# A change to a kernel

A Trainium2 kernel in raw Bass. Each change is traced through the code before it is run; then its result is given, and at the end why.

## The inputs

From the reference program:

~~~python
kernel_name = 'mk_prb_d2_jaxref_r8_069a81'
~~~

The reference program's inputs, by name, type and shape:

~~~text
L0_attn_x: float32 [1, 2048, 128]
L0_attn_Wq: float32 [128, 128]
L0_attn_Wk: float32 [128, 128]
L0_attn_Wv: float32 [128, 128]
L0_attn_Wo: float32 [128, 128]
L0_attn_bo: float32 [128]
L0_ffn_Wqkv: float32 [6, 128, 3072]
L0_ffn_q_scale: float32 [6, 64]
L0_ffn_k_scale: float32 [6, 64]
L0_ffn_Wo: float32 [6, 1024, 128]
L0_ffn_ln_g: float32 [6, 128]
L0_ffn_ln_b: float32 [6, 128]
L0_ffn_W1: float32 [6, 128, 682]
L0_ffn_b1: float32 [6, 682]
L0_ffn_W2: float32 [6, 341, 128]
L0_ffn_b2: float32 [6, 128]
L1_attn_theta_log: float32 [64]
L1_attn_nu_log: float32 [64]
L1_attn_gamma_log: float32 [64]
L1_attn_B_re: float32 [64, 128]
L1_attn_B_im: float32 [64, 128]
L1_attn_C_re: float32 [128, 64]
L1_attn_C_im: float32 [128, 64]
L1_attn_D: float32 [128]
L1_ffn_fast_b: float32 [16, 16]
L1_ffn_w_fc: float32 [512, 128]
L1_ffn_w_proj: float32 [128, 512]
L1_ffn_u: float32 [512, 16]
L1_ffn_v: float32 [16, 128]
L1_ffn_gate: float32 []
~~~

## The kernel

This version passes the check below. Parts that the changes do not touch are left out, as marked.

~~~python
from contextlib import ExitStack
import concourse.bass as bass
import numpy as np
from concourse import mybir
F32 = mybir.dt.float32
BF16 = mybir.dt.bfloat16
F32R = mybir.dt.float32r
I32 = mybir.dt.int32
HI_BITS = -4096
ALU = mybir.AluOpType
ACT = mybir.ActivationFunctionType
AX = mybir.AxisListType
P = 128
T = 2048
D = 128
NT = T // P
NG = 4
GT = T // NG
BANK = 512
DEPTH = 6
HEADS = 16
DH = 64
WIN = 32
INNER = HEADS * DH
FF = int(D * 4 * 2 / 3)
FCH = [(c * P, min(P, FF - c * P)) for c in range(-(-FF // P))]
PAD = WIN
XW = PAD + T + P + 1
UT = 4
UNITS = NT * UT
BODY = 8
WCH = 2 * INNER // BANK
LAG = 5
CREDIT = 8
MASKED = -1.0e30
LN_EPS = 1e-5
ROUND = 12582912.0
FH = 512
FC = FH // P
NPAR = 3 + 2 * len(FCH)
def flat(ap):
    return ap.rearrange("p a b -> p (a b)")
def program(nc, a, out):
    ctx = ExitStack()
    with ctx:
        def sb(name, shape, dt=F32):
            return ctx.enter_context(nc.sbuf_tensor(name, shape, dt))
        def sem(name):
            return ctx.enter_context(nc.semaphore(name))
        PS = ctx.enter_context(nc.psum_tensor("PS", [P, 8, BANK], F32))
        XT = sb("XT", [P, T])
        XN = sb("XN", [P, T])
# ... lines 53 to 107 left out
def stage_norm_input(nc, a, m):
    PS, XT, XN, X0, X1 = m["PS"], m["XT"], m["XN"], m["X0"], m["X1"]
    with ExitStack() as ctx:
        def sb(name, shape, dt=F32):
            return ctx.enter_context(nc.sbuf_tensor(name, shape, dt))
        def sem(name):
            return ctx.enter_context(nc.semaphore(name))
# ... lines 115 to 118 left out
        mean_done = sem("mean_done")
        centred = sem("centred")
        squared = sem("squared")
        var_done = sem("var_done")
# ... lines 123 to 152 left out
        def _(pool):
            pool.memset(m["mean_w"][:, :], 1.0 / D).then_inc(m["const_ready"], 1)
            pool.memset(m["eps_c"][:, :], LN_EPS).then_inc(m["const_ready"], 1)
            pool.memset(X0[:, :], 0.0).then_inc(m["const_ready"], 1)
            pool.memset(X1[:, :], 0.0).then_inc(m["const_ready"], 1)
# ... lines 158 to 174 left out
        def _(act):
# ... lines 176 to 178 left out
            for g in range(NG):
                act.wait_ge(centred, g + 1)
                act.activation(sqr[:, g * GT:(g + 1) * GT], XN[:, g * GT:(g + 1) * GT], ACT.Square)\
                   .then_inc(squared, 1)
            def upper_w(c):
                act.wait_ge(m["w_cut_ready"], c + 1)
                act.activation(m["w_hi"][:, c * BANK:(c + 1) * BANK], m["w_cut"][c % 2][:, :].bitcast(F32), ACT.Copy)\
                   .then_inc(m["w_hi_ready"], 1)
# ... lines 187 to 202 left out
        def _(dve):
            dve.wait_ge(m["loaded_const"], 16)
            dve.tensor_copy(m["ident_bf"][:, :], m["ident"][:, :]).then_inc(m["ident_ready"], 1)
            for g in range(NG):
                dve.wait_ge(mean_done, g + 1)
                dve.tensor_tensor(XN[:, g * GT:(g + 1) * GT], XT[:, g * GT:(g + 1) * GT], PS[:, 4 + g, :],
                                  ALU.subtract).then_inc(centred, 1)
            def layernorm():
                dve.wait_ge(m["const_ready"], 4)
                for g in range(NG):
                    cols = slice(g * GT, (g + 1) * GT)
                    dve.wait_ge(rstd_ready, 1 + g // 2)
                    dve.tensor_tensor(XN[:, cols], XN[:, cols], sqr[:, cols], ALU.mult).then_inc(xn_ready, 1)
                for g in range(NG):
                    cols = slice(g * GT, (g + 1) * GT)
                    dve.wait_ge(xn_ready, g + 1)
                    dve.tensor_copy(X0[0:64, PAD + g * GT:PAD + (g + 1) * GT], XN[0:64, cols]).then_inc(x0_set, 1)
# ... lines 220 to 231 left out
def stage_mixed_attention(nc, a, m):
    PS, XT, XN, maskf, bmask = m["PS"], m["XT"], m["XN"], m["a_maskf"], m["a_bmask"]
    LH, E = 4, 8
    LW = LH * E
    GW = D - LW
    GH = GW // E
    BLK = 64
    PA = PS[:, 0, :]
    PB = PS[0:LW, 1, :]
    SCO = PS[:, 2:4, :].rearrange("p b n -> p (b n)").rearrange("p (h n) -> p h n", h=LH)
    PTB = PS[:, 4:6, :].rearrange("p b n -> p (b n)")
    QF = PS[0:GW, 6, 0:P]
    CT = PS[:, 6, P:2 * P]
    OG = PS[:, 6, 2 * P:2 * P + GW]
    OL = PS[:, 6, 2 * P + GW:2 * P + GW + LH * (E + 1)].rearrange("p (h e) -> p h e", h=LH)
    CX = PS[0:GW, 7, 0:GW + 1]
    with ExitStack() as ctx:
        def sb(name, shape, dt=F32):
            return ctx.enter_context(nc.sbuf_tensor(name, shape, dt))
        def sem(name):
            return ctx.enter_context(nc.semaphore(name))
# ... lines 253 to 290 left out
        S = sems
        block = ctx.enter_context(nc.Block())
        TB = 4
        def n_(b, j):
            return b * TB + (CREDIT + j + 1)
        def n2(b, j, i):
            return b * (2 * TB) + (CREDIT + 2 * j + i + 1)
        def credit(eng, names):
            for n in names:
                eng.sem_inc(sems[n], CREDIT)
        def tiles(eng, slot):
            for k in range(TB):
                slot(0, k, lambda lag, k=k: k >= lag)
            with eng.Fori(1, NT // TB) as b:
                for k in range(TB):
                    slot(b, k, lambda lag: True)
            for k in range(3):
                slot(NT // TB, k, lambda lag, k=k: k < lag)
        @block.tensor
        def _(pe):
            def slot(b, k, on_):
# ... lines 312 to 340 left out
                def scores(hs):
                    j = k - 1
                    first = isinstance(b, int) and b == 0 and j == 0
                    for h in hs:
                        pe.matmul(SCO[:, h, :], m["ident_bf"][:, :], mask[:, 0 if first else 1, :],
                                  start=(h % 2 == 0), stop=False, skip_group_check=True)
                    for h in hs:
                        for c in range(2):
                            last = pe.matmul(SCO[:, h, c * P:(c + 1) * P], qz[j % 2][:, h, :],
                                             kt[(j - 1 + c) % 4][:, :], start=False, stop=True,
                                             skip_group_check=True)
                    return last
                def linear(i):
                    j = k - 1
                    rows = slice(BLK * i, BLK * i + BLK)
                    pe.wait_ge(S["dve_cn"], n2(b, j, i) - 1)
                    pe.matmul(OG[rows, :], qft[j % 2][:, rows], cn[i][:, :], start=True, stop=True)
                    pe.wait_ge(S["dve_kf"], n_(b, j))
                    pe.wait_ge(S["act_vx"], n_(b, j))
                    pe.matmul(CX, kf[j % 2][rows, :], vx[j % 2][rows, :], start=True, stop=True)\
                      .then_inc(S["pe_cx"], 1)
# ... lines 362 to 393 left out
            def slot(b, k, on_):
                n = n_(b, k)
                i = k % 2
                if on_(0):
                    act.wait_ge(S["pe_proj"], n)
                    act.wait_ge(S["pool_qd"], n - 2)
                    act.wait_ge(S["pool_kp"], n - 2)
                    act.wait_ge(S["act_ke"], n - 2)
                    act.activation(qk[i][:, :], PA[:, 0:2 * D], ACT.Copy).then_inc(S["act_qk"], 1)
                    act.wait_ge(S["pe_sc"], n - 2)
                    act.activation(kt[k % 4][:, :], PA[0:LW, 3 * D:4 * D], ACT.Copy).then_inc(S["act_kt"], 1)
                    act.activation(qz[i][:, :, :].rearrange("p h n -> p (h n)"), PB, ACT.Copy)\
                       .then_inc(S["act_qz"], 1)
                    act.wait_ge(S["pe_cx"], n2(b, k - 2, 1))
                    act.activation(vx[i][:, 0:GW], PA[:, 2 * D + LW:3 * D], ACT.Copy).then_inc(S["act_vx"], 1)
                    act.wait_ge(S["pe_pv"], n - 3)
                    act.activation(vl[k % 4][:, :, 0:E],
                                   PA[:, 2 * D:2 * D + LW].rearrange("p (h e) -> p h e", h=LH), ACT.Copy)\
                       .then_inc(S["act_vl"], 1)
                if on_(3):
                    act.wait_ge(S["pe_ct"], n_(b, k - 3))
                if on_(1):
                    j = k - 1
                    act.wait_ge(S["pe_qft"], n_(b, j))
                    act.wait_ge(S["pe_cx"], n2(b, j - 2, 1))
                    act.activation(qft[j % 2][:, :], QF, ACT.Copy).then_inc(S["act_qfe"], 1)
                if on_(3):
                    act.wait_ge(S["pe_out"], n_(b, k - 3) - 1)
                    act.activation(oct_[:, :], CT, ACT.Copy).then_inc(S["act_cte"], 1)
                if on_(2):
                    j = k - 2
                    act.wait_ge(S["pe_pt"], n_(b, j))
                    act.wait_ge(S["pe_pv"], n_(b, j) - 1)
                    act.activation(pt[:, :], PTB, ACT.Copy).then_inc(S["act_pte"], 1)
                if on_(0):
                    act.wait_ge(S["act_qk"], n)
                    act.wait_ge(S["dve_kf"], n - 2)
                    act.activation(ke[i][:, :], qk[i][:, D + LW:2 * D], ACT.Exp).then_inc(S["act_ke"], 1)
                    act.wait_ge(S["pool_qd"], n)
                    act.wait_ge(S["pool_qf"], n - 2)
                    act.activation(qe[i][:, :], qd[i][:, :], ACT.Exp).then_inc(S["act_qe"], 1)
                if on_(1):
                    j = k - 1
                    act.wait_ge(S["dve_sm"], n_(b, j))
                    act.wait_ge(S["pe_pt"], n_(b, j) - 2)
                    act.activation(pr[j % 2][:, :, :], sm[:, :, :], ACT.Exp, scale=float(E) ** -0.5)\
                       .then_inc(S["act_ex"], 1)
# ... lines 441 to 444 left out
        def _(dve):
            def heads(x, n=GH):
                return x.rearrange("p (h e) -> p h e", h=n)
            def slot(b, k, on_):
# ... lines 449 to 454 left out
                def context(j, i):
                    nb = n2(b, j, i)
                    dve.wait_ge(S["pe_cx"], nb)
                    dve.wait_ge(S["dve_cn"], nb - 1)
                    dve.tensor_tensor(cx[:, :], CX, cx[:, :], ALU.add).then_inc(S["dve_cxa"], 1)
                    dve.wait_ge(S["dve_cxa"], nb)
                    dve.tensor_scalar(cd[:, :], cx[:, GW:GW + 1], 1e-6, None, ALU.add).then_inc(S["dve_cda"], 1)
                    dve.wait_ge(S["dve_cda"], nb)
                    dve.reciprocal(cr[:, :], cd[:, :]).then_inc(S["dve_cra"], 1)
                    dve.wait_ge(S["dve_cra"], nb)
                    dve.scalar_tensor_tensor(out=cn[(i + 1) % 2][:, :], in0=cx[:, 0:GW], scalar=cr[:, 0:1],
                                             in1=bmask[:, :], op0=ALU.mult, op1=ALU.mult).then_inc(S["dve_cn"], 1)
# ... lines 467 to 506 left out
                if on_(3):
                    j = k - 3
                    cols = bass.ds(b * (TB * P) + j * P, P)
                    dve.scalar_tensor_tensor(out=XT[:, cols], in0=CT, scalar=m["a_bo"][:, 0:1], in1=XT[:, cols],
                                             op0=ALU.add, op1=ALU.add).then_inc(S["dve_xt"], 1)
# ... lines 512 to 522 left out
        def _(pool):
            def heads(x):
                return x.rearrange("p (h e) -> p h e", h=GH)
            def slot(b, k, on_):
                n = n_(b, k)
                i = k % 2
                if on_(0):
                    pool.wait_ge(S["pe_proj"], n - 2)
                    pool.tensor_tensor(xs[i][:, :], XN[:, bass.ds(b * (TB * P) + k * P, P)],
                                       ones[:, 0:1].to_broadcast([P, P]), ALU.mult).then_inc(S["pool_xs"], 1)
                if on_(1):
                    j = k - 1
                    pool.wait_ge(S["dve_qi"], n - 1)
                    pool.wait_ge(S["act_qe"], n - 1)
                    pool.wait_ge(S["pe_qft"], n - 3)
                    pool.tensor_tensor(heads(qf[j % 2][:, :]), heads(qe[j % 2][:, :]),
                                       qi[j % 2][:, :].unsqueeze(2).to_broadcast([P, GH, E]), ALU.mult)\
                        .then_inc(S["pool_qf"], 1)
                if on_(0):
                    pool.wait_ge(S["act_qk"], n)
                    pool.wait_ge(S["dve_qm"], n)
                    pool.wait_ge(S["act_qe"], n - 2)
                    pool.wait_ge(S["dve_kf"], n - 2)
                    pool.tensor_tensor(heads(qd[i][:, :]), heads(qk[i][:, LW:D]),
                                       qm[i][:, :].unsqueeze(2).to_broadcast([P, GH, E]), ALU.subtract)\
                        .then_inc(S["pool_qd"], 1)
                    pool.tensor_scalar(kp[i][:, :], qk[i][:, D + LW:2 * D], 0.0, None, ALU.max)\
                        .then_inc(S["pool_kp"], 1)
# ... lines 551 to 566 left out
def stage_layers(nc, a, m):
    PS, X0, X1 = m["PS"], m["X0"], m["X1"]
# ... lines 569 to 574 left out
    QK = [PS[:, 0, :], PS[:, 1, :]]
    VB = PS[:, 2, :]
    TR = PS[:, 3, :]
    PO = PS[:, 4, :]
    SO = PS[:, 5:7, :]
    SC, OC, OE = 0, 2 * 2 * WIN, DH + 1
    AC = PS[:, 7, 0:P]
    LN = BANK - P
    MU, VA, RB = PS[:, 5, LN:BANK], PS[:, 6, LN:LN + 1], PS[:, 5, LN:BANK]
    MU_E, VA_E, RB_E = PS[:, 7, LN:BANK], PS[:, 7, LN:LN + 1], PS[:, 7, LN:BANK]
    with ExitStack() as ctx:
        def sb(name, shape, dt=F32):
            return ctx.enter_context(nc.sbuf_tensor(name, shape, dt))
        def sem(name):
            return ctx.enter_context(nc.semaphore(name))
# ... lines 590 to 625 left out
        scale_step, scale_ready, tern_step = sem("scale_step"), sem("scale_ready"), sem("tern_step")
        ready = sem("ready")
        unit_sems = {n: sem("u_" + n) for n in (
            "qk_done", "v_done", "tr_done", "pv_done", "s_done", "wo_done", "po_done",
            "sq_ready", "v_ready", "qkt_ready", "po_ready", "p_ready",
            "ss_ready", "qn_ready", "cm_ready", "qr_ready", "ri_ready", "on_ready", "mx_ready", "sm_ready",
            "kp_ready", "sg_ready", "rn_ready", "rs_ready")}
        S = unit_sems
        x_cut_ready, x_hi_ready, x_lo_ready = (sem(n) for n in ("x_cut_ready", "x_hi_ready", "x_lo_ready"))
        x_staged, tab_ready, lay_ready, x1_ready = (sem(n) for n in ("x_staged", "tab_ready", "lay_ready", "x1_ready"))
        mean_done, centred, squared, var_done, var_ready, rstd_ready, spread, scaled, xn_ready = (
            sem(n) for n in ("f_mean_done", "f_centred", "f_squared", "f_var_done", "f_var_ready", "f_rstd_ready",
                             "f_spread", "f_scaled", "f_xn_ready"))
        ha_done, hg_done, gl_ready, h_ready, mo_done, x0_ready = (
            sem(n) for n in ("ha_done", "hg_done", "gl_ready", "h_ready", "mo_done", "x0_ready"))
        block = ctx.enter_context(nc.Block())
        def n_unit(l, b, j):
            return l * UNITS + b * BODY + (CREDIT + j + 1)
        def n_po(l, b, k):
            return l * (UNITS + 1) + b * BODY + (CREDIT + k - 3 + 1)
        def n_tile(l, b, t):
            return l * (NT + 1) + b * 2 + (t + 1)
        def n_x1(l, b, t):
            return l * (2 * NT) + b * 4 + 2 * (t + 1)
        def n_ln(l, b, k):
            return l * NT + b * 2 + (CREDIT + k // UT - 1)
        def layer_slots(eng, slot, l, after=None):
            for b in range(2):
                for k in range(BODY):
                    if (b, k) != (0, 0):
                        slot(l, b, k, lambda lag, s=b * BODY + k: s >= lag)
            with eng.Fori(2, UNITS // BODY) as b:
                for k in range(BODY):
                    slot(l, b, k, lambda lag: True)
            for k in range(LAG):
                slot(l, UNITS // BODY, k, lambda lag, k=k: k < lag)
                if after is not None:
                    after(k)
        def first_slot(slot, l):
            slot(l, 0, 0, lambda lag: lag == 0)
        @block.sync
        def _(sp):
            def load_qkv(l):
                sp.dma_start(wqkv[:, :], a["L0_ffn_Wqkv"][bass.ds(l, 1), :, :].rearrange("o p n -> p (o n)"))\
                  .then_inc(loaded_qkv, 16)
            def load_wo(l):
                sp.dma_start(flat(wo[:, :, :]), a["l_wo"][bass.ds(l, 1), :, :].rearrange("o p n -> p (o n)"))\
                  .then_inc(loaded_wo, 16)
            def load_mlp(l):
                sp.dma_start(w1[:, :], a["L0_ffn_W1"][bass.ds(l, 1), :, :].rearrange("o p n -> p (o n)"))\
                  .then_inc(loaded_mlp, 16)
                sp.dma_start(flat(w2[:, :, :]), a["l_w2"][bass.ds(l, 1), :, :].rearrange("o p n -> p (o n)"))\
                  .then_inc(loaded_mlp, 16)
                sp.dma_start(par[:, :], a["l_par"][bass.ds(l, 1), :, :].rearrange("o p n -> p (o n)"))\
                  .then_inc(loaded_mlp, 16)
            with sp.Fori(0, DEPTH - 1) as l:
                sp.wait_ge(S["v_done"], n_unit(l, 0, UNITS - 1))
                load_qkv(l + 1)
                sp.wait_ge(S["wo_done"], n_unit(l, 0, UNITS - 1))
                load_wo(l + 1)
                sp.wait_ge(x0_ready, l * (2 * NG) + 2 * NG + CREDIT)
                load_mlp(l + 1)
        @block.tensor
        def _(pe):
            def mean(out_, cols):
                pe.matmul(out_, m["mean_w"][:, :], X1[:, cols], start=True, stop=True).then_inc(mean_done, 1)
            def variance(out_):
                pe.matmul(out_, sqt[:, :], m["mean_w"][:, 0:1], start=True, stop=True).then_inc(var_done, 1)
            def spread_out(out_):
                pe.matmul(out_, rl[:, 0:1].to_broadcast([P, P]), m["ident"][:, :], start=True, stop=True)\
                  .then_inc(spread, 1)
            def slot(l, b, k, on_):
# ... lines 698 to 704 left out
                    def heads_of(w):
                        return w[:, :].rearrange("p (s n) -> p s n", s=2)[:, :, g * 256:(g + 1) * 256]
# ... lines 707 to 710 left out
                def values(windows):
                    g, par_ = k % UT, (k // UT) % 2
                    wv = wqkv[:, 2 * INNER + g * 256:2 * INNER + (g + 1) * 256].rearrange(
                        "p (r h e) -> p h r e", r=2, h=2)
                    for w in windows:
                        for h in range(2):
                            last = pe.matmul(VB[64 * h:64 * h + 64, w * P:(w + 1) * P],
                                             xs[par_][:, WIN * w:WIN * w + 2 * WIN], wv[:, h, :, :],
                                             start=True, stop=True)
                    return last
# ... lines 721 to 733 left out
                        j = k - 3
                        pe.wait_ge(S["p_ready"], n_unit(l, b, j))
                        for p in range(2):
                            last = pe.transpose(PO[:, p * P:(p + 1) * P], pr[j % 2][:, p, :], m["ident"][:, :])
                    last.then_inc(S["po_done"], 1)
                if on_(5):
                    j = k - 5
                    g = j % UT
                    if g == 0:
                        pe.wait_ge(x1_ready, n_x1(l, b, j // UT) - 2 + CREDIT)
                    pe.wait_ge(S["po_ready"], n_po(l, b, k) - 1)
                    for p in range(2):
                        last = pe.matmul(AC, wo[:, 2 * g + p, :], po[(k - 1) % 2][:, (2 + p) * P:(3 + p) * P],
                                         start=(g == 0 and p == 0), stop=(g == UT - 1 and p == 1))
                    last.then_inc(S["wo_done"], 1)
                if on_(2):
                    j = k - 2
                    pe.wait_ge(S["qr_ready"], n_unit(l, b, j))
                    pe.wait_ge(S["qkt_ready"], n_unit(l, b, j) - 1)
                    for p in range(4):
                        last = pe.transpose(TR[:, p * P:(p + 1) * P], qr[j % 2][:, p * P:(p + 1) * P], m["ident"][:, :])
                    last.then_inc(S["tr_done"], 1)
                if on_(4):
                    pe.wait_ge(S["on_ready"], n_unit(l, b, k - 4))
                if k % UT == 0 and on_(9):
                    pe.wait_ge(scaled, n_ln(l, b, k) - 1)
                if on_(3):
                    pe.wait_ge(S["sm_ready"], n_unit(l, b, k - 3))
                    pe.wait_ge(S["v_ready"], n_unit(l, b, k - 3))
                    pe.wait_ge(S["po_ready"], n_po(l, b, k))
                first_tile = isinstance(b, int) and b == 0 and k - 2 < UT
                def open_with_mask():
                    for h in range(2):
                        pe.matmul(SO[:, h, SC:SC + P], m["ident_bf"][:, :], mask[:, 0 if first_tile else 1, :],
                                  start=True, stop=False, skip_group_check=True)
                if on_(0):
                    values((3,)).then_inc(S["v_done"], 1)
                elif on_(3):
                    open_with_mask()
                if k % UT == 1 and on_(6):
                    pe.wait_ge(x1_ready, n_x1(l, b, k // UT - 2) + CREDIT)
                    mean(MU, bass.ds(b * (2 * P) + (k // UT - 2) * P + PAD, P))
                if k % UT == 2 and on_(7):
                    pe.wait_ge(squared, n_ln(l, b, k))
                    variance(VA)
                if k % UT == 3 and on_(8):
                    pe.wait_ge(rstd_ready, n_ln(l, b, k))
                    spread_out(RB)
                if on_(3):
                    j = k - 3
                    for p in range(2):
                        for w in range(4):
                            for h in range(2):
# ... lines 787 to 803 left out
                                last = pe.matmul(SO[WIN * w:WIN * w + WIN, h, SC + p * 64:SC + (p + 1) * 64],
                                                 qkt[g][rows, p, WIN + WIN * w:2 * WIN + WIN * w],
                                                 qkt[g][rows, 2 + p, WIN * w:WIN * w + 2 * WIN],
                                                 start=False, stop=True, skip_group_check=True)
                    last.then_inc(S["s_done"], 1)
            def hidden(l, g, c):
                o, n = FCH[c]
                if c == 0:
                    pe.wait_ge(xn_ready, l * NT + (4 * g + 4 + CREDIT))
                if g > 0:
                    pe.wait_ge(h_ready, l * (NG * 3) + (g - 1) * 3 + c + 1)
                x = xc[:, g * GT:(g + 1) * GT]
                pe.matmul(PS[0:n, 2 * c + 1, :], w1[:, FF + o:FF + o + n], x, start=True, stop=True)\
                  .then_inc(hg_done, 1)
                pe.matmul(PS[0:n, 2 * c, :], w1[:, o:o + n], x, start=True, stop=True).then_inc(ha_done, 1)
            def outp(l, g):
                pe.wait_ge(h_ready, l * (NG * 3) + g * 3 + 3)
                if g == 1:
                    pe.wait_ge(scaled, l * NT + (NT + CREDIT))
                if g >= 2:
                    pe.wait_ge(x0_ready, l * (2 * NG) + 2 * (g - 1) + CREDIT)
                for c, (o, n) in enumerate(FCH):
                    last = pe.matmul(PS[:, 6 + g % 2, :], w2[0:n, c, :], hb[g % 2][c][0:n, :],
                                     start=(c == 0), stop=(c == len(FCH) - 1))
                last.then_inc(mo_done, 1)
            def early(l, k):
                if k == 2:
                    pe.wait_ge(loaded_mlp, l * 48 + 48)
                    pe.wait_ge(S["sq_ready"], n_unit(l, 0, UNITS - 1))
                    pe.wait_ge(S["qn_ready"], n_unit(l, 0, UNITS - 1))
                    hidden(l, 0, 0)
                if k == 3:
                    pe.wait_ge(S["v_ready"], n_unit(l, 0, UNITS - 1))
                    pe.wait_ge(S["qkt_ready"], n_unit(l, 0, UNITS - 1))
                    hidden(l, 0, 1)
            def start(l):
                pe.wait_ge(loaded_qkv, l * 16 + 16)
                pe.wait_ge(w_hi_ready, l * WCH + WCH)
                pe.wait_ge(w_lo_ready, l * WCH + WCH)
                first_slot(slot, l)
            def mlp(l, more):
                pe.wait_ge(x1_ready, n_x1(l, 0, NT - 1) + CREDIT)
                mean(MU_E, slice(PAD + (NT - 1) * P, PAD + NT * P))
                pe.wait_ge(S["po_ready"], n_po(l, 0, UNITS + 3))
                pe.wait_ge(scaled, l * NT + (NT - 1 + CREDIT))
                hidden(l, 0, 2)
                pe.wait_ge(squared, l * NT + (NT + CREDIT))
                variance(VA_E)
                hidden(l, 1, 0)
                pe.wait_ge(rstd_ready, l * NT + (NT + CREDIT))
                spread_out(RB_E)
                outp(l, 0)
                for g in range(1, NG):
                    for c in range(len(FCH)):
                        if (g, c) != (1, 0):
                            hidden(l, g, c)
                        if c == 0 and g > 1:
                            outp(l, g - 1)
                if more:
# ... lines 863 to 865 left out
            for s in (S["qk_done"], S["v_done"], S["tr_done"], S["pv_done"], S["s_done"], S["wo_done"], S["po_done"],
                      mean_done, var_done, spread):
                pe.sem_inc(s, CREDIT)
            pe.wait_ge(ready, 3)
            def layer(l, more):
                pe.wait_ge(loaded_wo, l * 16 + 16)
                layer_slots(pe, slot, l, lambda k: early(l, k))
                mlp(l, more)
            start(0)
            with pe.Fori(0, DEPTH - 1) as l:
                layer(l, True)
            layer(DEPTH - 1, False)
        @block.scalar
        def _(act):
            def squares(n, cols):
                act.wait_ge(centred, n)
                act.wait_ge(var_done, n - 1)
                act.activation(sqt[:, :], xc[:, cols], ACT.Square).then_inc(squared, 1)
            def slot(l, b, k, on_):
                if on_(3):
                    j = k - 3
                    act.wait_ge(S["sm_ready"], n_unit(l, b, j))
                    act.wait_ge(S["po_done"], n_po(l, b, k) - 2)
                    act.activation(pr[j % 2][:, :, :].rearrange("p a b -> p (a b)"),
                                   sm[j % 2][:, :, :, :].rearrange("p a b c -> p (a b c)"), ACT.Exp)\
                       .then_inc(S["p_ready"], 1)
                if k % UT == 2 and on_(7):
                    squares(n_ln(l, b, k), bass.ds(b * (2 * P) + (k // UT - 2) * P, P))
                if on_(0):
                    act.wait_ge(S["qk_done"], n_unit(l, b, k))
                    act.wait_ge(S["ss_ready"], n_unit(l, b, k) - 2)
                    act.activation(sq[k % 2][:, :], QK[k % 2], ACT.Square).then_inc(S["sq_ready"], 1)
                    if k % UT == 3:
                        upper_x(l, b, k // UT + 1)
                if on_(3) or on_(4):
                    act.wait_ge(S["po_done"], n_po(l, b, k))
                    lo, hi = (0 if on_(3) else 2 * P), (4 * P if on_(4) else 2 * P)
                    if on_(3):
                        act.wait_ge(S["pv_done"], n_unit(l, b, k - 3) - 2)
                    if on_(4):
                        act.wait_ge(S["wo_done"], n_unit(l, b, k - 4) - 2)
                    act.activation(po[k % 2][:, lo:hi], PO[:, lo:hi], ACT.Copy).then_inc(S["po_ready"], 1)
                if on_(2):
                    j = k - 2
                    act.wait_ge(S["tr_done"], n_unit(l, b, j))
                    act.wait_ge(S["kp_ready"], n_unit(l, b, j))
                    act.activation(qkt[j % UT][:, :, WIN:WIN + P], TR.rearrange("p (a b) -> p a b", a=4), ACT.Copy)\
                       .then_inc(S["qkt_ready"], 1)
                if on_(0):
                    act.wait_ge(S["v_done"], n_unit(l, b, k))
                    act.wait_ge(S["pv_done"], n_unit(l, b, k) - 4)
                    act.activation(vs[k % 4][:, :, :, 0:DH], VB.rearrange("p (w r e) -> p w r e", w=4, r=2),
                                   ACT.Copy).then_inc(S["v_ready"], 1)
            def upper_x(l, b, t):
                act.wait_ge(x_cut_ready, n_tile(l, b, t) + CREDIT)
                act.wait_ge(S["qk_done"], n_unit(l, b, (t - 1) * UT - 1))
                act.activation(x_hi[t % 2][:, :], x_cut[:, :].bitcast(F32), ACT.Copy).then_inc(x_hi_ready, 1)
            def upper_w(l, c):
                act.wait_ge(w_cut_ready, l * WCH + (c + 1))
                act.wait_ge(S["qk_done"], n_unit(l, 0, -1))
                act.activation(w_hi[:, c * BANK:(c + 1) * BANK], w_cut[c % 2][:, :].bitcast(F32), ACT.Copy)\
                   .then_inc(w_hi_ready, 1)
            def mlp(l, more):
                for g in range(NG):
                    for c, (o, n) in enumerate(FCH):
                        i = 3 * g + c
                        act.wait_ge(hg_done, l * (NG * 3) + (i + 1))
                        act.wait_ge(h_ready, l * (NG * 3) + (i + 1 - 2)) if i >= 2 else None
                        act.activation(gl[i % 2][0:n, :], PS[0:n, 2 * c + 1, :], ACT.Gelu,
                                       bias=par[0:n, 3 + 3 + c:3 + 3 + c + 1]).then_inc(gl_ready, 1)
                        if i == 0:
                            squares(l * NT + (NT + CREDIT), slice((NT - 1) * P, NT * P))
                        if more and i in (4, 6, 8, 10):
                            upper_w(l + 1, i // 2 - 2)
                        if more and i == 9:
                            upper_x(l + 1, 0, 0)
                if more:
# ... lines 943 to 947 left out
            def layer(l, more):
                layer_slots(act, slot, l)
                act.wait_ge(loaded_mlp, l * 48 + 48)
                mlp(l, more)
# ... lines 952 to 957 left out
        def _(dve):
            for s in (S["ss_ready"], S["sg_ready"], S["qn_ready"], S["cm_ready"], S["qr_ready"], S["ri_ready"], S["on_ready"],
                      S["mx_ready"], S["sm_ready"], x1_ready, x0_ready, centred, var_ready, scaled, xn_ready,
                      x_cut_ready, x_lo_ready):
                dve.sem_inc(s, CREDIT)
# ... lines 963 to 966 left out
            def heads(x):
                return x.rearrange("p (h e) -> p h e", e=DH)
            def halve_x(l, b, t):
                n = n_tile(l, b, t)
                x = xs[t % 2][:, WIN:WIN + P]
                dve.wait_ge(x_staged, n)
                dve.wait_ge(x_hi_ready, n - 1 + CREDIT)
                dve.tensor_scalar(x_cut[:, :], x.bitcast(I32), HI_BITS, None, ALU.bitwise_and).then_inc(x_cut_ready, 1)
                dve.wait_ge(x_cut_ready, n + CREDIT)
                dve.wait_ge(S["qk_done"], n_unit(l, b, (t - 1) * UT - 1))
                dve.tensor_tensor(x_lo[t % 2][:, :], x, x_cut[:, :].bitcast(F32), ALU.subtract).then_inc(x_lo_ready, 1)
            def halve_w(l, c):
                n = l * WCH + (c + 1)
                w = wqkv[:, c * BANK:(c + 1) * BANK]
                dve.wait_ge(loaded_qkv, l * 16 + 16)
                dve.wait_ge(w_hi_ready, n - 2)
                dve.tensor_scalar(w_cut[c % 2][:, :], w.bitcast(I32), HI_BITS, None, ALU.bitwise_and)\
                   .then_inc(w_cut_ready, 1)
                dve.wait_ge(w_cut_ready, n)
                dve.wait_ge(S["qk_done"], n_unit(l, 0, -1))
                dve.tensor_tensor(w_lo[:, c * BANK:(c + 1) * BANK], w, w_cut[c % 2][:, :].bitcast(F32), ALU.subtract)\
                   .then_inc(w_lo_ready, 1)
            def centre(mu, n, c0):
                dve.wait_ge(mean_done, n)
                static = isinstance(c0, int)
                dve.tensor_tensor(xc[:, slice(c0, c0 + P) if static else bass.ds(c0, P)],
                                  X1[:, slice(PAD + c0, PAD + c0 + P) if static else bass.ds(c0 + PAD, P)],
                                  mu, ALU.subtract).then_inc(centred, 1)
            def variance(va, n):
                dve.wait_ge(var_done, n)
                dve.wait_ge(rstd_ready, n - 1)
                dve.tensor_scalar(ve[:, :], va, LN_EPS, None, ALU.add).then_inc(var_ready, 1)
            def scale(rb, n, cols):
                dve.wait_ge(spread, n)
                dve.wait_ge(squared, n)
                dve.tensor_tensor(xc[:, cols], xc[:, cols], rb, ALU.mult).then_inc(scaled, 1)
            def affine(l, n, cols):
                dve.wait_ge(loaded_mlp, l * 48 + 48)
                dve.wait_ge(scaled, n)
                dve.tensor_scalar(xc[:, cols], xc[:, cols], par[:, 0:1], par[:, 1:2], ALU.mult, ALU.add)\
                   .then_inc(xn_ready, 1)
            def slot(l, b, k, on_):
# ... lines 1009 to 1025 left out
                if on_(4):
# ... lines 1027 to 1029 left out
                    dve.tensor_tensor(on[j % 2][:, :, :, :].rearrange("p r h e -> p h r e"), o[:, :, :, 0:DH],
                                      ri[j % 2][:, :, :].unsqueeze(3).to_broadcast([P, 2, 2, DH]), ALU.mult)\
                       .then_inc(S["on_ready"], 1)
                if k % UT == 2 and on_(7):
                    centre(MU, n_ln(l, b, k), b * (2 * P) + (k // UT - 2) * P)
                if k % UT == 3 and on_(8):
                    variance(VA, n_ln(l, b, k))
                if k % UT == 0 and on_(9):
                    scale(RB, n_ln(l, b, k) - 1, bass.ds(b * (2 * P) + (k // UT - 3) * P, P))
                if on_(2):
                    j = k - 2
# ... lines 1041 to 1063 left out
                if on_(0):
# ... lines 1065 to 1070 left out
                    dve.tensor_scalar(sg[k % 2][:, :], ss[k % 2][:, :], 1e-24, None, ALU.max)\
                       .then_inc(S["sg_ready"], 1)
                if k % UT == 2 and on_(0):
                    halve_x(l, b, k // UT + 1)
                if k % UT == 0 and on_(9):
                    affine(l, n_ln(l, b, k) - 1, bass.ds(b * (2 * P) + (k // UT - 3) * P, P))
                if on_(5) and k % UT == 0:
                    j = k - 5
                    dve.wait_ge(S["wo_done"], n_unit(l, b, j))
                    t0 = b * (2 * P) + (j // UT) * P + PAD
                    for h in range(2):
                        r = slice(64 * h, 64 * h + 64)
                        dve.tensor_tensor(X1[r, bass.ds(t0 + h, P)], AC[r, :], X0[r, bass.ds(t0 + h, P)], ALU.add)\
                           .then_inc(x1_ready, 1)
            def ternary_scales():
                step = [0]
                def chain(ins):
                    step[0] += 1
                    ins.then_inc(scale_step, 1)
                    dve.wait_ge(scale_step, step[0])
# ... lines 1091 to 1100 left out
            def mlp(l, more):
                last_tile = l * NT + (NT + CREDIT)
                centre(MU_E, last_tile, (NT - 1) * P)
                for g in range(NG):
                    for c, (o, n) in enumerate(FCH):
# ... lines 1106 to 1115 left out
                        if i == 2:
                            cols = slice((NT - 1) * P, NT * P)
                            scale(RB_E, last_tile, cols)
                            affine(l, last_tile, cols)
                        if c == 0 and g > 0:
                            residual(l, g - 1)
                        if not more and i == 3:
                            ternary_scales()
                        if more and i in (3, 5, 7, 9):
                            halve_w(l + 1, i // 2 - 1)
                        if more and i == 8:
                            halve_x(l + 1, 0, 0)
                if more:
                    first_slot(slot, l + 1)
                residual(l, NG - 1)
            def residual(l, g):
                dve.wait_ge(mo_done, l * NG + (g + 1))
                for h in range(2):
                    r = slice(64 * h, 64 * h + 64)
                    c0 = PAD + h + g * GT
                    dve.scalar_tensor_tensor(out=X0[r, c0:c0 + GT], in0=PS[r, 6 + g % 2, :], scalar=par[r, 2:3],
                                             in1=X1[r, c0:c0 + GT], op0=ALU.add, op1=ALU.add)\
                       .then_inc(x0_ready, 1)
            def layer(l, more):
                layer_slots(dve, slot, l)
                dve.wait_ge(loaded_mlp, l * 48 + 48)
                mlp(l, more)
# ... lines 1143 to 1148 left out
        def _(pool):
# ... lines 1150 to 1158 left out
            def stage(l, b, t):
                if not (isinstance(b, int) and b == 0 and t < 2):
                    pool.wait_ge(S["v_done"], n_unit(l, b, (t - 1) * UT - 1))
                pool.tensor_tensor(xs[t % 2][:, :], X0[:, bass.ds(b * (2 * P) + t * P, WIN + P)],
                                   ones[:, 0:1].to_broadcast([P, WIN + P]), ALU.mult).then_inc(x_staged, 1)
            def table(l, b, t):
                if not (isinstance(b, int) and b == 0 and t < 2):
                    pool.wait_ge(S["cm_ready"], n_unit(l, b, (t - 1) * UT - 1))
                pool.tensor_tensor(
                    tab[t % 2][:, :, :].rearrange("p (s c) e -> p s (c e)", s=2),
                    lay4[:, :].rearrange("p (s n) -> p s n", s=2),
                    rot[:, bass.ds(b * 2 + t, 1), :].to_broadcast([P, 2, 2 * DH]), ALU.mult).then_inc(tab_ready, 1)
            def deviation(n):
                pool.wait_ge(var_ready, n)
                pool.wait_ge(spread, n - 1)
                pool.tensor_tensor(rl[:, :], ve[:, :], half_c[:, 0:1], ALU.pow).then_inc(rstd_ready, 1)
            def slot(l, b, k, on_):
                if k % UT == 3 and on_(8):
                    deviation(n_ln(l, b, k))
                if on_(1):
                    j = k - 1
                    n = n_unit(l, b, j)
                    i = j % 2
                    pool.wait_ge(S["qn_ready"], n)
                    pool.wait_ge(S["qr_ready"], n - 2)
                    pool.wait_ge(tab_ready, n_tile(l, b, j // UT))
                    for s in range(2):
                        for h in range(2):
                            def part(x, hh):
                                return x[:, 256 * s:256 * s + 256].rearrange(
                                    "p (n h e) -> p n h e", n=4, h=2)[:, :, hh, :]
                            last = pool.tensor_tensor(
                                part(rs[i], h), part(qn[i], 1 - h),
                                tab[(j // UT) % 2][:, 2 * s + 1, 32 * h:32 * h + 32].unsqueeze(1)
                                .to_broadcast([P, 4, 32]), ALU.mult)
                    last.then_inc(S["rs_ready"], 1)
                if on_(0):
                    n = n_unit(l, b, k)
                    i = k % 2
                    g = k % UT
                    pool.wait_ge(S["s_done"], n - 4)
                    pool.wait_ge(S["qkt_ready"], n - 4)
                    pool.tensor_tensor(qkt[g][:, 2:4, 0:WIN], qkt[g][:, 2:4, P:P + WIN],
                                       kshift[:, 0:1].unsqueeze(2).to_broadcast([P, 2, WIN]), ALU.mult)\
                        .then_inc(S["kp_ready"], 1)
                    if k % UT == 1:
                        stage(l, b, k // UT + 1)
                    if k % UT == 2:
                        table(l, b, k // UT + 1)
                    pool.wait_ge(S["sg_ready"], n)
                    pool.wait_ge(S["qn_ready"], n - 2)
                    pool.tensor_tensor(rn[i][:, :], sg[i][:, :], half_c[:, :], ALU.pow).then_inc(S["rn_ready"], 1)
            def start(l, first):
                if not first:
                    pool.wait_ge(x0_ready, l * (2 * NG) + (2 - 2 * NG + CREDIT))
                    pool.wait_ge(x_lo_ready, l * (NT + 1) + CREDIT)
                pool.tensor_tensor(lay4[:, :], xpos[:, :], qks[:, bass.ds(l, 1), :].rearrange("p o n -> p (o n)"),
                                   ALU.mult).then_inc(lay_ready, 1)
                stage(l, 0, 0)
                pool.wait_ge(lay_ready, l + 2)
                table(l, 0, 0)
                first_slot(slot, l)
            def layer(l, more):
                pool.wait_ge(x0_ready, l * (2 * NG) + CREDIT)
                layer_slots(pool, slot, l)
                deviation(l * NT + (NT + CREDIT))
                if more:
                    start(l + 1, False)
# ... lines 1227 to 1245 left out
def stage_last_layer(nc, a, m, out):
    PS, XT, XN, X0 = m["PS"], m["XT"], m["XN"], m["X0"]
    HID = 64
    STEPS = T.bit_length() - 1
    TWO_PI = 2.0 * np.pi
    TP_HI = float(np.float32(6.28125))
    TP_LO = float(np.float32(TWO_PI - 6.28125))
    PI_F = float(np.nextafter(np.float32(np.pi), np.float32(0)))
    with ExitStack() as ctx:
        def sb(name, shape, dt=F32):
            return ctx.enter_context(nc.sbuf_tensor(name, shape, dt))
        def sem(name):
            return ctx.enter_context(nc.semaphore(name))
# ... lines 1259 to 1277 left out
        x1_set, v_step, a_step, p_step = sem("l_x1_set"), sem("l_v_step"), sem("l_a_step"), sem("l_p_step")
        mean_done, centred, squared, var_done, logged, rstd_ready, xn_ready = (
            sem("l_" + n) for n in ("mean_done", "centred", "squared", "var_done", "logged", "rstd_ready", "xn_ready"))
        lam_exp, lam_sin, lam_set, pow_done, pow_ready = (
            sem("l_" + n) for n in ("lam_exp", "lam_sin", "lam_set", "pow_done", "pow_ready"))
# ... lines 1283 to 1291 left out
        def every(s, place, lo, hi):
            return hs[:, :].rearrange("p (m q) -> p m q", q=2 << s)[:, lo:hi, place]
# ... lines 1294 to 1301 left out
        for s, count, states in levels:
            before = len(scan)
            for lo in range(0, count, BANK):
                hi = min(lo + BANK, count)
                scan.append((s, before, hi - lo, *states(lo, hi)))
        fill = [("hidden", i) for i in range(NG * FC)] + [("project", i) for i in range((NG - 1) * FC)]
        YB = (2, 3, 4, 0)
        BB = (5, 6, 7, 1)
        def behind(n):
            return fill[n - 1:n] if n >= 1 else []
        @block.sync
        def _(sp):
            for g in range(NG):
                sp.wait_ge(yo_ready, g + 1)
                sp.dma_start(out[0, g * GT:(g + 1) * GT, :].rearrange("(n p) d -> p n d", p=P),
                             yo[:, 4 * g:4 * g + 4, :]).then_inc(stored, 16)
            sp.wait_ge(stored, 16 * NG)
        @block.tensor
        def _(pe):
# ... lines 1321 to 1335 left out
            for g in range(NG):
# ... lines 1337 to 1339 left out
                if g == 1:
                    pe.wait_ge(centred, NG)
                    pe.wait_ge(bt_ready, 1)
                    pe.transpose(PS[:, 0, 0:P], bs[:, :], m["ident"][:, :]).then_inc(bt_done, 1)
# ... lines 1344 to 1349 left out
            def hidden(i):
                g, c = i // FC, i % FC
                if i >= 2:
                    pe.wait_ge(relu_ready, i - 1)
                pe.matmul(PS[:, 6 + i % 2, :], wtt[:, c, :], XN[:, g * GT:(g + 1) * GT], start=True, stop=True)\
                  .then_inc(h_done, 1)
            def power(s):
                pe.matmul(PS[:, 5, 0:P], la[:, s, P:2 * P], la[:, s, 0:P], start=True, stop=True)
                pe.matmul(PS[:, 5, P:2 * P], la[:, s, 0:P], la[:, s, P:2 * P], start=True, stop=True)\
                  .then_inc(pow_done, 1)
            def project(i):
                g, c = i // FC, i % FC
                if c == 0:
                    pe.wait_ge(rr_ready, FC * (g + 1))
                pe.matmul(PS[:, YB[g], :], wtt[:, FC + c, :], rr[:, c, g * GT:(g + 1) * GT], start=(c == 0),
                          stop=False)
            pe.wait_ge(bu_ready, NG)
            pe.wait_ge(lam_set, 2)
            for n, (s, before, count, source, target) in enumerate(scan):
                if 0 < n and s > 0 and n <= STEPS:
                    pe.wait_ge(pow_ready, s)
                if before:
                    pe.wait_ge(hs_ready, before)
                if n >= 2:
                    pe.wait_ge(hs_ready, n - 1)
# ... lines 1375 to 1398 left out
        def _(act):
# ... lines 1400 to 1410 left out
            for g in range(NG):
                act.wait_ge(centred, g + 1)
                act.activation(sqr[:, g * GT:(g + 1) * GT], XN[:, g * GT:(g + 1) * GT], ACT.Square)\
                   .then_inc(squared, 1)
# ... lines 1415 to 1439 left out
        def _(pool):
            for i in range(NG * FC):
                g, c = i // FC, i % FC
                r = rr[:, c, g * GT:(g + 1) * GT]
                pool.wait_ge(relu_ready, i + 1)
                pool.tensor_tensor(r, r, r, ALU.mult).then_inc(rr_ready, 1)
        @block.vector
        def _(dve):
# ... lines 1448 to 1458 left out
            def chain(ins):
                step[0] += 1
                ins.then_inc(v_step, 1)
                dve.wait_ge(v_step, step[0])
# ... lines 1463 to 1473 left out
            for g in range(NG):
                cols = slice(g * GT, (g + 1) * GT)
                dve.wait_ge(mean_done, g + 1)
                dve.tensor_tensor(XN[:, cols], XT[:, cols], PS[:, g, :], ALU.subtract).then_inc(centred, 1)
            dve.tensor_scalar(bs[:, :], m["l_b"][:, :], ex[:, 2:3], None, ALU.mult).then_inc(bt_ready, 1)
            dve.wait_ge(lam_exp, 3)
# ... lines 1480 to 1493 left out
            dve.wait_ge(bu_ready, NG)
            for n, (s, before, count, source, target) in enumerate(scan):
                dve.wait_ge(sh_done, n + 1)
                if before:
                    dve.wait_ge(hs_ready, before)
                dve.tensor_tensor(target, PS[:, n % 2, 0:count], target, ALU.add).then_inc(hs_ready, 1)
            for g in range(NG):
# ... lines 1501 to 1506 left out
def constants():
# ... lines 1508 to 1525 left out
    mask = np.stack([np.where(v, 0.0, MASKED) for v in (np.tile(first, 2), np.tile(ok, 2))], 1)
# ... lines 1527 to 1540 left out
    def chunks(v):
        z = np.zeros((DEPTH, len(FCH) * P), np.float32)
        z[:, :FF] = v
        return z.reshape(DEPTH, len(FCH), P).transpose(0, 2, 1)
# ... lines 1545 to 1551 left out
    def f(n):
        return np.asarray(x[n])
    def twice(n):
        return np.concatenate([f(n), f(n)])
# ... lines 1556 to 1575 left out
_INS = ["L0_attn_x", "L0_ffn_Wqkv", "L0_ffn_W1", "L1_ffn_fast_b", "L1_ffn_v"]
_OUTS = [((1, T, D), "float32")]
def kernel(**inputs):
# ... lines 1579 to 1585 left out
    for name, v in given.items():
        v = np.ascontiguousarray(v)
        arrays[f"in_{name}_dram"] = v
        args[name] = nc.dram_tensor(f"in_{name}_dram", v.shape, mybir.dt.from_np(v.dtype), kind="ExternalInput").ap()
    shape, dtype = _OUTS[0]
    out = nc.dram_tensor("out_0_dram", shape, mybir.dt.from_np(np.dtype(dtype)), kind="ExternalOutput").ap()
# ... lines 1592 to 1595 left out
~~~

## The check

Each version is built for the chip and then run in the instruction-level simulator with its race detector on. The run must end, and the outputs must be finite and agree with the reference within bounds. A version can fail by a data race, a semaphore race, a deadlock, NaN or inf, wrong values, a read of memory that it has not written, or a refusal by the build. The simulator fills memory that was never written with NaN and refuses most reads of bytes that still belong to an earlier tile. The race detector takes semaphore waits and drains, with what follows from them, as order. Queue order serves between TensorE's matmuls and transposes, except in the row-tile case below; on another engine it does not order a compute instruction's write after an earlier compute instruction's read, whatever the distance. It also counts as data races, when nothing orders them, two engines on one PSUM bank and 32-partition quadrant, reads included; two matmuls from different row tiles of one tiling mode into one bank and quadrant; and two Pool instructions in which different Q7 cores both read or both write the same 16 partitions, the cores being counted from each operand's start partition. A wait on an engine's compute instruction covers its earlier compute instructions. Most reads of SBUF or PSUM bytes last written under another tensor's name are refused, padding included.

## Change 1, to the kernel above

~~~diff
--- before.py
+++ after.py
@@ -649,7 +649,7 @@
             return l * (2 * NT) + b * 4 + 2 * (t + 1)
         def n_ln(l, b, k):
             return l * NT + b * 2 + (CREDIT + k // UT - 1)
-        def layer_slots(eng, slot, l, after=None):
+        def layer_slots(eng, slot, l, before=None):
             for b in range(2):
                 for k in range(BODY):
                     if (b, k) != (0, 0):
@@ -658,9 +658,9 @@
                 for k in range(BODY):
                     slot(l, b, k, lambda lag: True)
             for k in range(LAG):
+                if before is not None:
+                    before(k)
                 slot(l, UNITS // BODY, k, lambda lag, k=k: k < lag)
-                if after is not None:
-                    after(k)
         def first_slot(slot, l):
             slot(l, 0, 0, lambda lag: lag == 0)
         @block.sync
@@ -757,6 +757,10 @@
                     pe.wait_ge(S["on_ready"], n_unit(l, b, k - 4))
                 if k % UT == 0 and on_(9):
                     pe.wait_ge(scaled, n_ln(l, b, k) - 1)
+                if k % UT == 2 and on_(7):
+                    pe.wait_ge(centred, n_ln(l, b, k))
+                if k % UT == 3 and on_(8):
+                    pe.wait_ge(var_ready, n_ln(l, b, k))
                 if on_(3):
                     pe.wait_ge(S["sm_ready"], n_unit(l, b, k - 3))
                     pe.wait_ge(S["v_ready"], n_unit(l, b, k - 3))
@@ -827,12 +831,12 @@
                                      start=(c == 0), stop=(c == len(FCH) - 1))
                 last.then_inc(mo_done, 1)
             def early(l, k):
-                if k == 2:
+                if k == 1:
                     pe.wait_ge(loaded_mlp, l * 48 + 48)
                     pe.wait_ge(S["sq_ready"], n_unit(l, 0, UNITS - 1))
                     pe.wait_ge(S["qn_ready"], n_unit(l, 0, UNITS - 1))
                     hidden(l, 0, 0)
-                if k == 3:
+                if k == 2:
                     pe.wait_ge(S["v_ready"], n_unit(l, 0, UNITS - 1))
                     pe.wait_ge(S["qkt_ready"], n_unit(l, 0, UNITS - 1))
                     hidden(l, 0, 1)
@@ -889,8 +893,6 @@
                     act.activation(pr[j % 2][:, :, :].rearrange("p a b -> p (a b)"),
                                    sm[j % 2][:, :, :, :].rearrange("p a b c -> p (a b c)"), ACT.Exp)\
                        .then_inc(S["p_ready"], 1)
-                if k % UT == 2 and on_(7):
-                    squares(n_ln(l, b, k), bass.ds(b * (2 * P) + (k // UT - 2) * P, P))
                 if on_(0):
                     act.wait_ge(S["qk_done"], n_unit(l, b, k))
                     act.wait_ge(S["ss_ready"], n_unit(l, b, k) - 2)
@@ -905,6 +907,8 @@
                     if on_(4):
                         act.wait_ge(S["wo_done"], n_unit(l, b, k - 4) - 2)
                     act.activation(po[k % 2][:, lo:hi], PO[:, lo:hi], ACT.Copy).then_inc(S["po_ready"], 1)
+                if k % UT == 2 and on_(7):
+                    squares(n_ln(l, b, k), bass.ds(b * (2 * P) + (k // UT - 2) * P, P))
                 if on_(2):
                     j = k - 2
                     act.wait_ge(S["tr_done"], n_unit(l, b, j))
~~~

### Trace

1. Hunks in order.
- `layer_slots` takes `before`; the callback runs ahead of each tail `slot` (b=8, k=0..4) instead of behind it.
- PE `slot` gains `wait_ge(centred, n_ln)` at k%4==2 with on_(7), and `wait_ge(var_ready, n_ln)` at k%4==3 with on_(8), both ahead of the SO work (banks 5, 6).
- `early` fires at k==1 (hidden(l,0,0), banks 1 and 0) and k==2 (hidden(l,0,1), banks 3 and 2).
- ACT `squares` (reads `xc`, writes `sqt`) moves behind the square of QK and the `po` copy, ahead of the `qkt` copy.

2. Call form. PE passes the lambda positionally, and DVE, ACT and Pool pass none. No printed caller uses `after=`, so the rename is harmless.

3. New wait values. The first time on_(7) holds at k%4==2 is b=1,k=2 (s=10). n_ln = 2+8+0-1 = 9, and `centred` holds credit 8 plus tile 0's one. At k=6 the value is 10, tile 1. In the tail (b=8,k=2) it is 16+8-1 = 23, tile 14, the fifteenth increment. `var_ready` at b=1,k=3 is also 9, and in the tail at k=3 it is 23. Each layer adds 16 to both, `mlp` supplying tile 15 for `centred`; `variance(va, n)` for tile 15 falls in partly left-out DVE `mlp` code, but `deviation(l*NT+NT+CREDIT)` needs the same count.

4. Can the PE wait on `centred` close a cycle? DVE runs `centre(MU, ...)` just after its on_(4) block, whose `on_ready` PE already awaits one line earlier. `centre` waits only on `mean_done`, from PE's preceding slot (k%4==1). For b=1,k=2 the mean was issued in b=1,k=1 (s=9, on_(6)). No cycle.

5. The same for `var_ready`. DVE `variance(VA, n)` waits on `var_done` n, issued by PE one slot earlier, and on `rstd_ready` n-1, from Pool for the previous tile. Pool's own `deviation` of n-1 waits on `var_ready` n-1 and `spread` n-2, both earlier. Tail k=3 has on_(4) and on_(8) true, with the increment in that same DVE slot. It closes, and it orders the VA read before later bank 6 writes.

6. `squares` moved. PE waits `squared` before `variance(VA)` in slot k. ACT must first pass `qk_done(k)`, `ss_ready` n-2, `po_done n_po(k)`, `pv_done` of unit k-5 and `wo_done` of unit k-6. PE already waits `po_ready n_po(k)` before the variance, so ACT reaches the copy without it; the next ACT item is `squares`. Its waits are `centred` n (step 4) and `var_done` n-1, four slots old. The `qkt` copy behind it waits for `tr_done(k-2)`, issued earlier in PE's slot, and is not needed before the variance: PE's `qkt_ready` wait in its on_(2) is for n-1. Other uses at that point sit in left-out lines. If the score lines wait `qkt_ready(k-2)`, they stand after the variance.

7. Does any reader rely on `sq_ready` or `po_ready` to cover the old place of `squares`? PE's variance waits `squared`; DVE `scale` waits `squared` before overwriting `xc`; `sqt` reuse is held by `var_done` n-1. All explicit.

8. hidden(l,0,0) before tail slot 1 overwrites banks 0 and 1. The last QK is unit 63, main k=7. Readers are the ACT square (`sq_ready` 63) and DVE normalisation (`qn_ready` 63), both still waited. Could `qn_ready` 63 need PE slot 1? Pool consumes it in tail slot 0. The DVE lines are left out; whether it lies in DVE tail slot 0 or 1, the printed dependencies before it are PE slots up to 0: scores of one slot back, PV of k-4, `wo_done(k-5)` at k=0, and `spread` from k=7. No cycle shows. `xn_ready` 4+8 covers tiles 0..3, long finished; `loaded_mlp` is waited.

9. hidden(l,0,1) before tail slot 2 uses banks 3 and 2. TR is written with on_(2), so tail k=0 and 1; unit 63's transpose is in slot 1, before this point. `qkt_ready` 63 comes from ACT slot 1, needing `tr_done` 63, `kp_ready` 63, `sm_ready` 62 and `po_done n_po(8,1)`, all from PE slot 1 or older. `v_ready` 63 is from ACT k=7. PE writes neither VB nor TR again before the gelu reads.

10. Do the early hidden results survive? Tail slots 1..4 write PO (4), SO, MU, VA and RB (5, 6) and AC (7); banks 0..3 stay untouched. ACT reads banks 1 and 3 of them in `mlp` behind `hg_done`.

11. `centred` and `var_ready` after credit have DVE as sole incrementer, and PE only adds monotone waits; PE waits `ready` 3 first. No different increments can meet these waits.

12. Weighing: no fault follows from the printed lines. The riskiest new access is hidden(l,0,0) over banks 0 and 1 two slots earlier, closed by `pe.wait_ge(S["qn_ready"], n_unit(l, 0, UNITS - 1))`. The left-out DVE and PE slot lines carry the remaining risk. The forecast is a pass.

Verdict before the run: it passes the check (chance of passing: 88 in 100).

### Result

The version passed the check.

## Why change 1 passed

A near version failed with a data race:

~~~text
PsumBankConflict: PSUM bank conflict (core 0): PE WRITE(PS) and the earlier DVE READ(PS) both use PSUM bank 5, partitions 0-31, and nothing orders them: the earlier instruction is DVE instruction #1074 and engine PE is only synchronized with DVE instructions through #1073.
Prior Instruction I-7965 : DVE TensorTensor wait:S[f_mean_done]>=R[DVE_tmp_7962] out=[dt.float32@xc_set+1792:[[2048, 128], [1, 128]]] in=[dt.float32@X1_set+1824:[[2209, 128], [1, 128]], dt.float32@PS_set+2944:[[4096, 128], [1, 128]]] op=AluOpType.subtract  update:S[f_centred]++1
[cut]
~~~

From that version to this one:

~~~diff
--- before.py
+++ after.py
@@ -758,4 +758,8 @@
                 if k % UT == 0 and on_(9):
                     pe.wait_ge(scaled, n_ln(l, b, k) - 1)
+                if k % UT == 2 and on_(7):
+                    pe.wait_ge(centred, n_ln(l, b, k))
+                if k % UT == 3 and on_(8):
+                    pe.wait_ge(var_ready, n_ln(l, b, k))
                 if on_(3):
                     pe.wait_ge(S["sm_ready"], n_unit(l, b, k - 3))
~~~

The exposed place is `MU`, columns of `PS[:, 5, LN:BANK]`. `SO = PS[:, 5:7, :]` shares that bank, and `open_with_mask()` writes it in the slot where DVE's `centre(MU, ...)` reads it.

The deciding rules come from the check's text. Two engines may not meet on one bank and quadrant unordered, and a wait on an engine's compute instruction covers its earlier compute instructions.

In the passing kernel ACT ran `squares`, with `act.wait_ge(centred, n)`, before the `po` copy. PE's `pe.wait_ge(S["po_ready"], n_po(l, b, k))` therefore carried the end of `centre` too. Change 1 puts `squares` behind that copy, so `po_ready` no longer says anything about `centred`.

The added `pe.wait_ge(centred, n_ln(l, b, k))` restores the order ahead of the mask matmuls. The near version lacks it. Its message names a DVE subtract that reads `PS_set`, waits on `f_mean_done` and updates `f_centred`. It is DVE #1074, while PE is synchronized only through #1073. The PE write is likely the mask matmul, since the cut message prints no operands for it.

The sibling wait on `var_ready` orders the `VA` read in bank 6. Whether its absence alone would race was not run. In the printed lines that read was already covered: Pool's `deviation` waits on `var_ready`, and PE waits on `rstd_ready` before `spread_out(RB)` and the score matmuls, while at k%4==3 no `open_with_mask()` stands ahead of that wait, since on_(0) holds in full slots and on_(3) is false in tail slot 3.

On a chip. No chip run of this version is shown, and a pass in the simulator leaves that open.

The trace in hindsight. The forecast was right. Steps 3 to 5 decided it: they show both new waits can be met, and step 5 names the `VA` read's order.

Step 7 is false at "All explicit": it lists `sqt` and `xc` but omits PE's mask write in `MU`'s bank 5, which had relied on `po_ready` covering `squares`. Step 4 tests the `centred` wait only for a cycle.

Step 10 is false at "banks 0..3 stay untouched": slot 1 has on_(2) true and transposes unit 63 into `TR`, bank 3. This is harmless, because `hidden(l, 0, 1)` follows it.

Step 12 ranks the early `hidden` as riskiest; the near run shows a race at `MU`. Steps 3, 6 and 8 rest partly on left-out lines. The pass settles the doubts about cycles and `qn_ready`.

To carry over. When a block with a wait moves behind an increment on its engine, list every other engine that waits on that increment and check which bank reads it had ordered through the moved wait.
